# A change to a kernel

A Trainium2 kernel in raw Bass. Each change is traced through the code before it is run; then its result is given, and at the end why.

## The inputs

From the reference program:

~~~python
kernel_name = 'mk_cond_resid_d4_seqx_r8_c6db6d'
~~~

The reference program's inputs, by name, type and shape:

~~~text
x: float32 [8, 128, 512]
itok_B_1_7: int32 [8]
itok_Bx16_0_63: int32 [8, 16]
itok_B_207_1644: int32 [8]
itok_B_0_2: int32 [8]
pos_BxS: int32 [8, 128]
itok_B_0_7: int32 [8]
mask_BxS_bf1: bool [8, 128]
L0_cond_weight: float32 [512, 512]
L0_cond_bias: float32 [512]
L0_cond_lora_a_weights: float32 [8, 16, 512]
L0_cond_lora_b_weights: float32 [8, 512, 16]
L0_cond_scaling_factors: float32 [8]
L1_cond_Wq: float32 [4096, 512]
L1_cond_Wk: float32 [1024, 512]
L1_cond_Wv: float32 [1024, 512]
L1_cond_Wo: float32 [512, 4096]
L1_cond_q_norm_w: float32 [128]
L1_cond_k_norm_w: float32 [128]
L1_cond_k_cache: float32 [64, 32, 8, 128]
L1_cond_v_cache: float32 [64, 32, 8, 128]
L2_cond_W: float32 [512, 512]
L2_cond_lora_A: float32 [5, 512, 32]
L2_cond_lora_B_w: float32 [512, 32]
L3_cond_wq: float32 [512, 4096]
L3_cond_wk: float32 [512, 1024]
L3_cond_wv: float32 [512, 1024]
L3_cond_wo: float32 [4096, 512]
L3_cond_aq: float32 [8, 512, 16]
L3_cond_bq: float32 [8, 16, 4096]
L3_cond_ak: float32 [8, 512, 16]
L3_cond_bk: float32 [8, 16, 1024]
L3_cond_av: float32 [8, 512, 16]
L3_cond_bv: float32 [8, 16, 1024]
L3_cond_ao: float32 [8, 4096, 16]
L3_cond_bo: float32 [8, 16, 512]
~~~

## The kernel

This version passes the check below. Parts that the changes do not touch are left out, as marked.

~~~python
from contextlib import ExitStack
import numpy as np
import concourse.bass as bass
from concourse import mybir
F32 = mybir.dt.float32
F32R = mybir.dt.float32r
BF16 = mybir.dt.bfloat16
I32 = mybir.dt.int32
U8 = mybir.dt.uint8
ALU = mybir.AluOpType
ACT = mybir.ActivationFunctionType
AX = mybir.AxisListType
B, S, DM = 8, 128, 512
P = 128
CH = DM // P
HD = 128
G, HG = 8, 4
HALF = HD // 2
QW = HG * HD
KVW = 2 * HD
PAGES, PSIZE, NPP = 64, 32, 16
CACHE = NPP * PSIZE
CC = CACHE // P
KH = (CACHE + S) // 2
# ... lines 25 to 30 stand in the diff
FMAX = float(np.finfo(np.float32).max)
LORA_SCALING2 = 16 / 32
TWO_PI = 2.0 * float(np.pi)
# ... lines 34 to 38 left out
class DenseSems:
    def __init__(self, sem, layer):
# ... lines 41 to 49 left out
        self.x_added = sem(layer + "_x_added")
class AttnSems:
    def __init__(self, sem, layer):
# ... lines 53 to 55 left out
        self.wqkv_split = sem(layer + "_wqkv_split")
        self.wo_hi = sem(layer + "_wo_hi")
        self.wo_split = sem(layer + "_wo_split")
        self.ao_split = sem(layer + "_ao_split")
# ... lines 60 to 65 left out
        self.qk_lo = sem(layer + "_qk_lo")
# ... lines 67 to 70 left out
        self.q_done = sem(layer + "_q_done")
        self.kv_done = sem(layer + "_kv_done")
        self.pv_done = sem(layer + "_pv_done")
        self.masked = sem(layer + "_masked")
# ... lines 75 to 82 stand in the diff
        self.roped_done = sem(layer + "_roped_done")
        self.vc_hi = sem(layer + "_vc_hi")
        self.vc_lo = sem(layer + "_vc_lo")
# ... lines 86 to 93 stand in the diff
        self.tables = sem(layer + "_tables")
        self.kv_in = [sem(layer + "_kv_in0"), sem(layer + "_kv_in1")]
        self.ao_in = [sem(layer + "_ao_in0"), sem(layer + "_ao_in1")]
class Pair:
    def __init__(self, hi, lo):
        self.hi, self.lo = hi, lo
    def __getitem__(self, key):
        return Pair(self.hi[key], self.lo[key])
def build(nc, d, out):
    ctx = ExitStack()
    with ctx:
        def sb(name, shape, dt=F32):
            return ctx.enter_context(nc.sbuf_tensor(name, shape, dt))
        def pair(name, shape):
            return Pair(sb(name + "_hi", shape, F32R), sb(name + "_lo", shape, F32R))
        def ps(name, width=512):
            return ctx.enter_context(nc.psum_tensor(name, [P, width], F32))
        def sem(name):
            return ctx.enter_context(nc.semaphore(name))
# ... lines 113 to 119 stand in the diff
        v = pair("v", [P, 2, CC + 1, HD])
        kT = pair("kT", [P, CACHE + S])
        qT = pair("qT", [P, QW])
        oT = pair("oT", [P, QW])
        probs = sb("probs", [P, HG, CACHE + S])
        pT = pair("pT", [P, 3, QW])
        qkv = sb("qkv", [P, QW + KVW])
        rope_a = sb("rope_a", [P, QW + HD])
        squares = rope_a
        rope_b = sb("rope_b", [P, QW + HD])
        roped = sb("roped", [P, QW + HD])
        cos_q = sb("cos_q", [P, B, HD])
        sin_q = sb("sin_q", [P, B, HD])
        cos_k = sb("cos_k", [P, B, HD])
        sin_k = sb("sin_k", [P, B, HD])
# ... lines 135 to 141 stand in the diff
        low = sb("low", [64, 2, S])
        low3_all = sb("low3", [P, B, S])
# ... lines 144 to 150 stand in the diff
        freqs = sb("freqs", [P, 2, HALF])
        norm_w = qkv[:, DM:DM + 4 * HALF].rearrange("p (k e) -> p k e", e=HALF)
        norm_n = ao_st
        part_i = sb("part_i", [P, 1], I32)
        part_f = sb("part_f", [P, 1])
        sumsq = sb("sumsq", [P, HG + 1])
        rstd = sb("rstd", [P, 2, HG + 1])
        eps = sb("eps", [P, HG + 1])
        neg_half = sb("neg_half", [P, HG + 1])
        neg_max = sb("neg_max", [P, HG])
        denom = sb("denom", [P, HG])
# ... lines 162 to 168 left out
        tp = [ps("tp0"), ps("tp1")]
        sc = [ps("sc0", 1024), ps("sc1", 1024)]
        kcT_ps, qT_ps, kT_ps = sc[1][:, 512:1024], sc[1][:, 0:QW], sc[0][:, 512:512 + S]
        pT_ps = [tp[0][:], tp[1][:], sc[0][:, 0:512], tp[0][:], tp[1][:]]
        pq = ps("pq")
        pkv = ps("pkv")
# ... lines 175 to 179 left out
        ident_made, numbers_made, positions_made = (sem(n) for n in (
            "ident_made", "numbers_made", "positions_made"))
        pool_step, dve_step = sem("pool_step"), sem("dve_step")
# ... lines 183 to 189 stand in the diff
            nc.tensor.matmul(outp, left.hi, right.lo, start=False, stop=False)
            return nc.tensor.matmul(outp, left.lo, right.hi, start=False, stop=stop)
        D0, A1, D2, A3 = DenseSems(sem, "d0"), AttnSems(sem, "a1"), DenseSems(sem, "d2"), AttnSems(sem, "a3")
# ... lines 193 to 196 left out
        dense_at = {key: i for i, key in enumerate(dense_order)}
# ... lines 198 to 205 left out
        def cnt(g, b, k, c=0):
            return g * (k * B) + (k * b + c)
        def steps(eng, step):
            step(0, 0)
            with eng.Fori(0, G - 1) as g:
                for b in range(1, B + 1):
                    step(g, b)
            for b in range(1, B):
                step(G - 1, b)
        def is_last(g, b):
# ... lines 216 to 223 stand in the diff
            sp.dma_start(ids[:], d["ids"]).then_inc(ids_in, 16)
            sp.dma_start(wo_st[:], d["w0"]).then_inc(D0.w_in, 16)
# ... lines 226 to 228 left out
            def load_a(src, b, rank):
                sp.dma_start(lora_a[:, b % 2, :, 0:rank], src).then_inc(a_in[b % 2], 16)
            for b in range(2):
                load_a(d["a0"][ids0[b]], b, RANK0)
                sp.dma_start(lora_b[b][0:RANK0], d["b0"][ids0[b]]).then_inc(b_in[b], 16)
            sp.dma_start(x[:, 2:B, :], d["x"][:, 2:B, :]).then_inc(x_in[1], 16)
            sp.dma_start(small_i[:, 0:B], d["lens"].to_broadcast([P, B])).then_inc(const_in, 16)
            sp.dma_start(small_i[:, B:2 * B], d["pos3"]).then_inc(const_in, 16)
            sp.dma_start(freqs[:], d["freqs"].to_broadcast([P, 2, HALF])).then_inc(const_in, 16)
            sp.dma_start(norm_w, d["norms"].to_broadcast([P, 4, HALF])).then_inc(const_in, 16)
            sp.dma_start(bias_bc, d["bias"].to_broadcast([P, DM])).then_inc(const_in, 16)
            sp.dma_start(attn_u8, d["attn"].to_broadcast([P, B * S])).then_inc(const_in, 16)
# ... lines 241 to 244 left out
            for b in range(2, B):
# ... lines 246 to 248 left out
                sp.dma_start(lora_b[b % 2][0:RANK0], d["b0"][ids0[b]]).then_inc(b_in[b % 2], 16)
            sp.wait_ge(D0.w_split, CH)
            sp.dma_start(wo_st[:], d["wo1"][0]).then_inc(A1.wo_in, 16)
            sp.wait_ge(masks1_made, 1)
            def load_kv(g, b):
                row, group = b % B, g + b // B
# ... lines 255 to 258 left out
                for j in range(NPP):
                    sp.dma_start(kv_st[PSIZE * (j % PPC):PSIZE * (j % PPC + 1), b % 2, j // PPC, :],
                                 d["kv"][pages[j], group]).then_inc(A1.kv_in[b % 2], 16)
            def load_weights(A, wqkv_d, wo_d, g, row):
                if row == 3:
                    sp.wait_ge(A.wqkv_split, g * CH + CH)
                    sp.dma_start(wqkv_st[:], wqkv_d[g + 1]).then_inc(A.wqkv_in, 16)
                if row == 5:
                    sp.wait_ge(A.wo_split, g * CH + CH)
# ... lines 268 to 280 left out
            sp.wait_ge(A1.wqkv_split, CH * G)
            sp.dma_start(wqkv_st[:], d["wqkv3"][0]).then_inc(A3.wqkv_in, 16)
            sp.wait_ge(A1.wo_split, CH * G)
            sp.dma_start(wo_st[:], d["w2"]).then_inc(D2.w_in, 16)
            sp.wait_ge(A1.out_done, STEPS)
            sp.dma_start(lora_b[0][0:RANK2], d["b2"]).then_inc(b_in[0], 16)
# ... lines 287 to 289 left out
            sp.wait_ge(D2.w_split, CH)
            sp.dma_start(wo_st[:], d["wo3"][0]).then_inc(A3.wo_in, 16)
            ids3 = load_ids(nc, sp, ids[0:1, 2 * B:3 * B], B, 7)
            for b in range(B):
# ... lines 294 to 297 left out
                load_a(d["a3"][ids3[b]], b, 3 * RANK3)
            sp.wait_ge(b_zeroed, 1)
            def load_b(g, b):
                row, group = b % B, g + b // B
# ... lines 302 to 308 stand in the diff
                sp.dma_start(b_qkv[2 * RANK3:3 * RANK3, t, QW + HD:QW + KVW], d["bv3"][who, group])\
                  .then_inc(A3.kv_in[t], 16)
                if used:
                    sp.wait_ge(A3.ao_split, cnt(g, b - 2, 1, 1))
                sp.dma_start(ao_st[:, t, :], d["ao3"][who, group]).then_inc(A3.ao_in[t], 16)
            for b in range(B):
                load_b(0, b)
                load_weights(A3, d["wqkv3"], d["wo3"], 0, b)
            with sp.Fori(1, G - 1) as g:
# ... lines 318 to 322 left out
            for b in range(B):
                if b < 2:
                    sp.wait_ge(A3.out_done, STEPS)
                else:
                    sp.wait_ge(final_sum, b - 1)
                sp.dma_start(lora_b[b % 2][0:RANK3], d["bo3"][ids3[b]]).then_inc(b_in[b % 2], 16)
# ... lines 329 to 333 left out
        def _(pe):
# ... lines 335 to 338 left out
            def dense(D, rank, before):
                def flip(kind, b):
# ... lines 341 to 343 left out
                    if kind == "out":
                        pe.wait_ge(D.x_added, b + 1)
                    transposes([(tp[i % 2][:, c * S:(c + 1) * S], x[:, b, c * P:(c + 1) * P])
                                for c in range(CH)]).then_inc(D.t_done, 1)
                before()
                flip("in", 0)
                for b in range(B):
# ... lines 351 to 359 left out
                    if b == 0:
                        pe.wait_ge(D.w_split, CH)
                    if b >= 2:
                        pe.wait_ge(D.x_added, b - 1)
# ... lines 364 to 382 left out
            def attention(A, cached):
                nch = CC + 1 if cached else 1
                def flip_cached(g, b):
                    pe.wait_ge(A.kv_in[b % 2], g * (16 * NPP * B // 2) + 16 * NPP * (b // 2 + 1))
                    transposes([(kcT_ps[:, c * P:(c + 1) * P], kv_st[:, b % 2, c, 0:HD])
                                for c in range(CC)]).then_inc(A.kc_t, 1)
                def flip_qk(g, b):
                    pe.wait_ge(A.roped_done, cnt(g, b, 1, 1))
                    transposes([(kT_ps, roped[:, QW:QW + HD])]).then_inc(A.qk_t, 1)
                    transposes([(qT_ps[:, h * P:(h + 1) * P], roped[:, h * HD:(h + 1) * HD])
# ... lines 393 to 415 stand in the diff
                        last = nc.tensor.matmul(pq[:], low3[:, row, :], b_qkv[:, b % 2, 0:QW],
                                                start=False, stop=True)
                    last.then_inc(A.q_done, 1)
                def scores(g, b, heads):
                    first = isinstance(g, int) and g * B + b == 0
                    for h in heads:
                        q = qT[:, h * HD:(h + 1) * HD]
                        if cached:
                            if h >= 2:
                                pe.wait_ge(A.masked, cnt(g, b, HG, h - 1))
                            for i, (ql, kr) in enumerate(((q.hi, kT.hi), (q.hi, kT.lo), (q.lo, kT.hi))):
                                for t in range(2):
                                    last = nc.tensor.matmul(sc[h % 2][:, 512 * t:512 * t + KH], ql,
# ... lines 429 to 431 left out
                        else:
                            last = three(sc[0][:, h * S:(h + 1) * S], q, kT[:, CACHE:CACHE + S],
                                         True, True)
                    if not cached:
                        last.then_inc(A.score_done, 1)
                def project_out(g, b, heads):
                    if heads[0] == 0:
# ... lines 439 to 463 stand in the diff
                    transposes([(pT_ps[c][:, h * P:(h + 1) * P], probs[:, h, c * P:(c + 1) * P])
# ... lines 465 to 471 stand in the diff
                    pe.wait_ge(A.p_lo, cnt(g, b, nch, c + 1))
                    three(pq[:], v[:, b % 2, c if cached else CC], pT[:, c % 3], c == 0,
# ... lines 474 to 481 stand in the diff
                    pe.wait_ge(A.qk_lo, cnt(g, b, 2, 2))
                    pe.wait_ge(A.kc_lo, cnt(g, b, 1, 1))
                    scores(g, b, [0, 1])
                    if not last:
                        project_kv(g, b + 1)
                    scores(g, b, [2, 3])
                    if not last:
                        project_q(g, b + 1)
                        pe.wait_ge(A.masked, cnt(g, b, HG, HG))
# ... lines 491 to 493 left out
                    pe.wait_ge(A.norm_done, cnt(g, b, HG, HG))
                    for c in range(2):
                        flip_p(g, b, c)
                    for c in range(2, nch):
                        flip_p(g, b, c)
                        if c == nch - 1 and not last:
                            flip_qk(g, b + 1)
# ... lines 501 to 503 left out
                def step3(g, b):
                    first, last = isinstance(g, int) and g * B + b == 0, is_last(g, b)
# ... lines 506 to 528 stand in the diff
            def before2():
                pe.wait_ge(A1.x_added, STEPS)
            dense(D0, RANK0, before0)
            pe.wait_ge(D0.t_lo, 2 * B)
            pe.wait_ge(D0.x_added, B)
# ... lines 534 to 537 left out
            pe.wait_ge(D2.x_added, B)
            pe.wait_ge(D2.low_sb, B)
            for b in range(B):
                pe.wait_ge(a_in[b % 2], a3_count(b))
                if b >= 1:
                    pe.wait_ge(low3_sb, b + 1)
# ... lines 544 to 556 stand in the diff
            def copy(o, i, **kw):
                return nc.scalar.activation(o, i, ACT.Copy, **kw)
            def dense(D, rank, scale_of, A):
                def hi(kind, b):
                    i = dense_at[kind, b]
                    act.wait_ge(D.t_done, i + 1)
                    copy(xT.hi[:, :, b, :], tp[i % 2][:].rearrange("p (c s) -> p c s", c=CH))\
                        .then_inc(D.t_hi, 1)
                hi("in", 0)
# ... lines 566 to 582 left out
            def attention(A, cached):
                nch = CC + 1 if cached else 1
                def keys_hi(g, b):
                    act.wait_ge(A.kc_t, cnt(g, b, 1, 1))
                    copy(kT.hi[:, 0:CACHE], kcT_ps).then_inc(A.kc_hi, 1)
                def values_hi(g, b):
                    act.wait_ge(A.kv_in[b % 2], g * (16 * NPP * B // 2) + 16 * NPP * (b // 2 + 1))
                    copy(v.hi[:, b % 2, 0:CC, :], kv_st[:, b % 2, :, HD:KVW]).then_inc(A.vc_hi, 1)
                def take_kv(g, b):
# ... lines 592 to 606 stand in the diff
                    act.wait_ge(A.qk_t, cnt(g, b, 2, 2))
                    copy(qT.hi[:], qT_ps).then_inc(A.qk_hi, 1)
                def p_hi(g, b, c):
                    act.wait_ge(A.p_t, cnt(g, b, nch, c + 1))
                    copy(pT.hi[:, c % 3, :], pT_ps[c]).then_inc(A.p_hi, 1)
                def o_hi(g, b):
                    act.wait_ge(A.pv_done, cnt(g, b, nch, nch))
                    copy(oT.hi[:], pq[:]).then_inc(A.o_hi, 1)
                def exp(g, b, h):
                    act.wait_ge(A.masked, cnt(g, b, HG, h + 1))
                    p = probs[:, h, :] if cached else probs[:, h, 0:S]
                    nc.scalar.activation(p, p, ACT.Exp, bias=neg_max[:, h:h + 1], scale=-1.0,
                                         accum_out=denom[:, h:h + 1]).then_inc(A.exp_done, 1)
                def norm(g, b, h):
                    act.wait_ge(A.recip_done, cnt(g, b, HG, h + 1))
                    copy(probs[:, h, :], probs[:, h, :], scale=recip[:, h:h + 1])\
                        .then_inc(A.norm_done, 1)
                if cached:
# ... lines 625 to 634 stand in the diff
                    exp(g, b, 0)
                    exp(g, b, 1)
                    if not last:
                        take_kv(g, b + 1)
# ... lines 639 to 642 left out
                    norm(g, b, 2)
                    if not last:
# ... lines 645 to 651 stand in the diff
                        if c == 2 and not last:
                            values_hi(g, b + 1)
# ... lines 654 to 656 left out
                def step3(g, b):
                    last = is_last(g, b)
# ... lines 659 to 666 stand in the diff
                    o_hi(g, b)
                steps(act, step1 if cached else step3)
# ... lines 669 to 672 left out
            dense(D2, RANK2, lambda b: LORA_SCALING2, A3)
            for b in range(B):
                act.wait_ge(low3_done, b + 1)
# ... lines 676 to 681 stand in the diff
            count = [0]
            scored = dve.alloc_register("scored")
# ... lines 684 to 687 left out
            def split(src, dst, hi_sem, lo_sem, i):
                vec.tensor_copy(dst.hi, src).then_inc(hi_sem, 1)
                dve.wait_ge(hi_sem, i + 1)
                vec.tensor_tensor(dst.lo, src, dst.hi.bitcast(F32), ALU.subtract).then_inc(lo_sem, 1)
            def dense(D, with_bias, between):
# ... lines 693 to 695 left out
                def lo(kind, b):
                    i = dense_at[kind, b]
                    dve.wait_ge(D.t_hi, i + 1)
                    vec.tensor_tensor(xT.lo[:, :, b, :], tp[i % 2][:].rearrange("p (c s) -> p c s", c=CH),
                                      xT.hi[:, :, b, :].bitcast(F32), ALU.subtract).then_inc(D.t_lo, 1)
                lo("in", 0)
                for b in range(B):
# ... lines 703 to 710 left out
                    vec.tensor_tensor(x[:, b, :], x[:, b, :], sc[b % 2][:, 0:DM], ALU.add)\
                        .then_inc(D.x_added, 1)
# ... lines 713 to 721 left out
            def attention(A, cached):
# ... lines 723 to 726 left out
                def lo(dst, src, hi_sem, value, lo_sem):
                    dve.wait_ge(hi_sem, value)
                    vec.tensor_tensor(dst.lo, src, dst.hi.bitcast(F32), ALU.subtract)\
                       .then_inc(lo_sem, 1)
                def keys_lo(g, b):
                    lo(kT[:, 0:CACHE], kcT_ps, A.kc_hi, cnt(g, b, 1, 1), A.kc_lo)
                def qk_lo(g, b):
                    lo(kT[:, CACHE:CACHE + S], kT_ps, A.qk_hi, cnt(g, b, 2, 1), A.qk_lo)
                    lo(qT[:], qT_ps, A.qk_hi, cnt(g, b, 2, 2), A.qk_lo)
                def p_lo(g, b, c):
# ... lines 737 to 759 stand in the diff
                           .then_inc(A.roped_done, 1)
# ... lines 761 to 779 stand in the diff
                    for c in range(CH):
# ... lines 781 to 793 stand in the diff
                    if not isinstance(g, int):
                        dve.wait_ge(A.score_done, scored)
                        dve.reg_add(scored, scored, 1)
                    else:
                        dve.wait_ge(A.score_done, cnt(g, b, HG if cached else 1, h + 1))
                def least(g, b, h):
                    wait_scores(g, b, h)
                    halves = lambda t: t.rearrange("p (t k) -> p t k", t=2)
                    vec.tensor_tensor_reduce(
                        out=halves(probs[:, h, :]), in0=halves(sc[h % 2][:])[:, :, 0:KH],
                        in1=halves(mask1[:, b % B, :]), scale=rstd[:, b % 2, h:h + 1], scalar=FMAX,
                        op0=ALU.add, op1=ALU.min, accum_out=neg_max[:, h:h + 1]).then_inc(A.masked, 1)
                def recip_of(g, b, h):
                    dve.wait_ge(A.exp_done, cnt(g, b, HG, h + 1))
                    vec.reciprocal(recip[:, h:h + 1], denom[:, h:h + 1]).then_inc(A.recip_done, 1)
                def step1(g, b):
                    first, last = isinstance(g, int) and g * B + b == 0, is_last(g, b)
# ... lines 811 to 817 left out
                    for h in (2, 3):
                        recip_of(g, b, h)
# ... lines 820 to 825 stand in the diff
                    for c in range(nch):
                        p_lo(g, b, c)
                        if c == 2 and not last:
                            keys_lo(g, b + 1)
                    if not last:
                        qk_lo(g, b + 1)
# ... lines 832 to 834 left out
                def step3(g, b):
                    first, last = isinstance(g, int) and g * B + b == 0, is_last(g, b)
                    wait_scores(g, b, 0)
                    for h in range(HG):
                        vec.tensor_tensor_reduce(
                            out=probs[:, h, 0:S], in0=sc[0][:, h * S:(h + 1) * S],
                            in1=mask3[:, b % B, :], scale=-SCALE, scalar=FMAX, op0=ALU.add,
                            op1=ALU.min, accum_out=neg_max[:, h:h + 1]).then_inc(A.masked, 1)
                    dve.wait_ge(A.exp_done, cnt(g, b, HG, HG))
                    vec.reciprocal(recip[:], denom[:]).then_inc(A.recip_done, 1)
                    dve.wait_ge(A.recip_done, cnt(g, b, 1, 1))
                    p = probs[:, :, 0:S]
                    vec.tensor_tensor(p, p, recip[:].rearrange("p (h o) -> p h o", o=1)
                                      .to_broadcast([P, HG, S]), ALU.mult).then_inc(A.norm_done, 1)
                    if b == 6 and next_group(g):
                        wqkv_hi(g, b)
# ... lines 851 to 870 stand in the diff
                    dve.wait_ge(numbers_made, 2)
                    vec.tensor_copy(small_f[:, 0:2 * B], small_i[:])
                    vec.tensor_copy(key_f, key_i)
                    link(vec.tensor_scalar(norm_w[:, 0:2], norm_w[:, 0:2], -SCALE, None, ALU.mult))
                    vec.tensor_scalar(norm_n[:],
                                      norm_w.rearrange("p (t u) e -> p t u e", u=2)[:, :, 1, :],
                                      -1.0, None, ALU.mult)
                    link(vec.tensor_copy(part_f[:], part_i[:]))
                    vec.tensor_scalar(small_f[:, 2 * B:3 * B], small_f[:, 0:B], part_f[:, 0:1], None,
                                      ALU.add).then_inc(positions_made, 1)
# ... lines 881 to 887 left out
            def between2(b):
                first_split(A3)(b)
                if b == 0:
# ... lines 891 to 894 left out
                    vec.memset(low3, 0.0).then_inc(low3_sb, 1)
                    dve.wait_ge(A1.vc_lo, STEPS)
                    vec.memset(b_qkv, 0.0).then_inc(b_zeroed, 1)
# ... lines 898 to 904 left out
            for b in range(B):
                dve.wait_ge(final_sum, b + 1)
# ... lines 907 to 909 left out
        def _(pool):
# ... lines 911 to 916 left out
            def tables(A, pos, freq, normed):
                ang, turns, part, arg_s, arg_c = (scratch[:, i * DM:(i + 1) * DM] for i in range(5))
# ... lines 919 to 940 left out
                sin, cos = by_row(scratch[:, 0:DM]), by_row(scratch[:, DM:2 * DM])
# ... lines 942 to 955 left out
            def attention(A, cached):
                def split_values(g, b):
                    pool.wait_ge(A.vc_hi, cnt(g, b, 1, 1))
                    dst = v[:, b % 2, 0:CC, :]
                    gp.tensor_tensor(dst.lo, kv_st[:, b % 2, :, HD:KVW], dst.hi.bitcast(F32),
                                     ALU.subtract).then_inc(A.vc_lo, 1)
                def split_v(g, b):
                    pool.wait_ge(A.v_hi, cnt(g, b, 1, 1))
                    dst = v[:, b % 2, CC, :]
                    gp.tensor_tensor(dst.lo, qkv[:, QW + HD:QW + KVW], dst.hi.bitcast(F32),
# ... lines 966 to 983 stand in the diff
                        gp.tensor_tensor(r, r, neg_half[:], ALU.pow).then_inc(A.scale_done, 1)
                        pool.wait_ge(A.rope_b, cnt(g, b, 1, 1))
                        pool.wait_ge(A.rope_parts, cnt(g, b, 1, 1))
                        gp.tensor_tensor(roped[:], rope_a[:], rope_b[:], ALU.add).then_inc(rope_sum, 1)
                        pool.wait_ge(rope_sum, cnt(g, b, 1, 1))
                        gp.tensor_tensor(roped[:, QW:QW + HD], roped[:, QW:QW + HD],
# ... lines 990 to 999 stand in the diff
                    if not is_last(g, b):
                        prepare(g, b + 1)
                    if b == B:
                        for c in range(CH):
                            pool.wait_ge(A.wo_hi, g * CH + CH + c + 1)
                            gp.tensor_tensor(wo.lo[:, c], wo_st[:, c], wo.hi[:, c].bitcast(F32),
                                             ALU.subtract).then_inc(A.wo_split, 1)
                    if b == 6 and next_group(g):
                        for c in range(CH):
                            pool.wait_ge(A.wqkv_hi, g * CH + CH + c + 1)
                            gp.tensor_tensor(wqkv.lo[:, c], wqkv_st[:, c], wqkv.hi[:, c].bitcast(F32),
                                             ALU.subtract).then_inc(A.wqkv_split, 1)
                steps(pool, step)
            gp.memset(ident[:], 0.0).then_inc(ident_made, 1)
# ... lines 1014 to 1024 left out
            gp.affine_select(out=mask3, in_=mask3, compare_op=ALU.is_ge, fill=0.0, base=0,
                             pattern=[[0, B], [-1, S]], channel_multiplier=1).then_inc(masks3_made, 1)
            tables(A3, small_f[:, B:2 * B], freqs[:, 1, :], False)
            attention(A3, False)
def load_ids(nc, eng, src, n, most):
    _, values = nc.values_load_multi_w_load_instructions(
        src, engines=[eng.engine], min_val=0, max_val=most,
# ... lines 1032 to 1044 left out
        return np.concatenate(parts, axis=3)
# ... lines 1046 to 1094 left out
~~~

## The check

Each version is built for the chip and then run in the instruction-level simulator with its race detector on. The run must end, and the outputs must be finite and agree with the reference within bounds. A version can fail by a data race, a semaphore race, a deadlock, NaN or inf, wrong values, a read of memory that it has not written, or a refusal by the build. The simulator fills memory that was never written with NaN and refuses most reads of bytes that still belong to an earlier tile.

## Change 1, to the kernel above

~~~diff
--- before.py
+++ after.py
@@ -25,6 +25,8 @@
 PPC = P // PSIZE
 STEPS = G * B
 RANK0, RANK2, RANK3 = 16, 32, 16
+OW = DM + RANK3
+OH = OW // 2
 SCALE = 1.0 / float(np.sqrt(HD))
 EPS = 1e-6
 NEG1 = -1e30
@@ -75,8 +77,8 @@
         self.exp_done = sem(layer + "_exp_done")
         self.recip_done = sem(layer + "_recip_done")
         self.norm_done = sem(layer + "_norm_done")
-        self.qkv_sb = sem(layer + "_qkv_sb")
-        self.squared = sem(layer + "_squared")
+        self.q_sb = sem(layer + "_q_sb")
+        self.kv_sb = sem(layer + "_kv_sb")
         self.summed = sem(layer + "_summed")
         self.rope_parts = sem(layer + "_rope_parts")
         self.scale_done = sem(layer + "_scale_done")
@@ -86,8 +88,6 @@
         self.v_hi = sem(layer + "_v_hi")
         self.v_lo = sem(layer + "_v_lo")
         self.rope_b = sem(layer + "_rope_b")
-        self.ao_done = sem(layer + "_ao_done")
-        self.low_added = sem(layer + "_low_added")
         self.o_hi = sem(layer + "_o_hi")
         self.o_lo = sem(layer + "_o_lo")
         self.x_added = sem(layer + "_x_added")
@@ -113,7 +113,8 @@
         x = sb("x", [P, B, DM])
         xT = pair("xT", [P, CH, B, S])
         wqkv = pair("wqkv", [P, CH, QW + KVW])
-        wo = pair("wo", [P, CH, DM])
+        wo_ao = pair("wo", [P, CH, OW])
+        wo, ao = wo_ao[:, :, 0:DM], wo_ao[:, :, DM:OW]
         wqkv_st = sb("wqkv_st", [P, CH, QW + KVW])
         wo_st = sb("wo_st", [P, CH, DM])
         kv_st = sb("kv_st", [P, 2, CC, KVW])
@@ -135,7 +136,7 @@
         mask = sb("mask", [P, B * (CACHE + S) // 2])
         mask1 = mask[:].bitcast(BF16).rearrange("p (b k) -> p b k", b=B)
         mask3 = mask[:, 0:B * S].rearrange("p (b k) -> p b k", b=B)
-        o_low = mask[0:RANK3, B * S:2 * B * S].rearrange("p (b k) -> p b k", b=B)
+        o_low = mask[:, B * S:B * (S + RANK3)].rearrange("p (b k) -> p b k", b=B)
         ident = sb("ident", [P, P])
         lora_a = sb("lora_a", [P, 2, CH, 3 * RANK3])
         lora_b = [roped[:, 0:DM], qkv[:, 0:DM]]
@@ -144,7 +145,6 @@
         low3 = low3_all[0:64]
         b_qkv = kv_st[0:64].rearrange("p t c w -> p t (c w)")[:, :, 0:QW + KVW]
         ao_st = sb("ao_st", [P, 2, HG * RANK3])
-        ao = pair("ao", [P, HG * RANK3])
         small_i = sb("small_i", [P, 2 * B], I32)
         small_f = sb("small_f", [P, 3 * B])
         lora_scale = sb("lora_scale", [RANK0, B])
@@ -183,7 +183,7 @@
         masks1_made, masks3_made = sem("masks1_made"), sem("masks3_made")
         low3_done, low3_sb, b_zeroed = sem("low3_done"), sem("low3_sb"), sem("b_zeroed")
         ao_hi, scale_step, rope_sum = sem("ao_hi"), sem("scale_step"), sem("rope_sum")
-        final_sum = sem("final_sum")
+        final_t, final_low, final_sum = sem("final_t"), sem("final_low"), sem("final_sum")
         x_final, out_stored = sem("x_final"), sem("out_stored")
         def three(outp, left, right, start, stop):
             nc.tensor.matmul(outp, left.hi, right.hi, start=start, stop=False)
@@ -216,8 +216,6 @@
             return isinstance(g, int) and g * B + b == STEPS - 1
         def next_group(g):
             return not isinstance(g, int) or g < G - 1
-        ROPE_PARTS1C, ROPE_PARTS3C = [(0, QW, cos_q), (QW, HD, cos_k)], [(0, QW + HD, cos_q)]
-        ROPE_PARTS1S, ROPE_PARTS3S = [(0, QW, sin_q), (QW, HD, sin_k)], [(0, QW + HD, sin_q)]
         block = ctx.enter_context(nc.Block())
         @block.sync
         def _(sp):
@@ -302,7 +300,7 @@
                 used = not (isinstance(g, int) and g * B + b < 2)
                 t, who = b % 2, ids3[row]
                 if used:
-                    sp.wait_ge(A3.q_done, cnt(g, b - 2, 1, 1))
+                    sp.wait_ge(A3.kv_done, cnt(g, b - 2, 1, 1))
                 sp.dma_start(b_qkv[0:RANK3, t, 0:QW], d["bq3"][who, group]).then_inc(A3.kv_in[t], 16)
                 sp.dma_start(b_qkv[RANK3:2 * RANK3, t, QW:QW + HD], d["bk3"][who, group])\
                   .then_inc(A3.kv_in[t], 16)
@@ -393,23 +391,29 @@
                                 for h in range(HG)]).then_inc(A.qk_t, 1)
                 def project_kv(g, b):
                     row = b % B
-                    if not (isinstance(g, int) and g * B + b < 3):
+                    bank = pkv if cached else tp[1]
+                    if not (isinstance(g, int) and g * B + b < 3) and cached:
                         pe.wait_ge(A.x_added, cnt(g, b, 1, -2))
+                    if not (isinstance(g, int) and g * B + b < 1) and not cached:
+                        pe.wait_ge(A.v_hi, cnt(g, b, 1))
                     for c in range(CH):
-                        if row == 0:
+                        if row == 0 and cached:
                             pe.wait_ge(A.wqkv_split, g * CH + CH * (b // B) + c + 1)
-                        last = three(pkv[:, 0:KVW], xT[:, c, row], wqkv[:, c, QW:QW + KVW], c == 0,
+                        last = three(bank[:, 0:KVW], xT[:, c, row], wqkv[:, c, QW:QW + KVW], c == 0,
                                      cached and c == CH - 1)
                     if not cached:
-                        pe.wait_ge(A.kv_in[b % 2], g * (48 * B // 2) + 48 * (b // 2 + 1))
-                        last = nc.tensor.matmul(pkv[:, 0:KVW], low3[:, row, :],
+                        last = nc.tensor.matmul(bank[:, 0:KVW], low3[:, row, :],
                                                 b_qkv[:, b % 2, QW:QW + KVW], start=False, stop=True)
                     last.then_inc(A.kv_done, 1)
                 def project_q(g, b):
                     row = b % B
                     if not (isinstance(g, int) and g * B + b < 2):
                         pe.wait_ge(A.o_lo, cnt(g, b, 1, -1))
+                    if not cached:
+                        pe.wait_ge(A.kv_in[b % 2], g * (48 * B // 2) + 48 * (b // 2 + 1))
                     for c in range(CH):
+                        if row == 0 and not cached:
+                            pe.wait_ge(A.wqkv_split, g * CH + CH * (b // B) + c + 1)
                         last = three(pq[:], xT[:, c, row], wqkv[:, c, 0:QW], c == 0,
                                      cached and c == CH - 1)
                     if not cached:
@@ -439,25 +443,30 @@
                         if b % B == 0:
                             pe.wait_ge(A.wo_split, g * CH + CH * (b // B + 1))
                         pe.wait_ge(A.o_lo, cnt(g, b, 1, 1))
-                        if isinstance(g, int) and g * B + b + 2 >= STEPS:
+                        if not cached:
+                            pe.wait_ge(A.ao_split, cnt(g, b, 1, 1))
+                            if not (isinstance(g, int) and g * B + b == 0):
+                                pe.wait_ge(A.x_added, cnt(g, b, 1))
+                        elif isinstance(g, int) and g * B + b + 2 >= STEPS:
                             pe.wait_ge(A.v_hi, STEPS)
                             if is_last(g, b):
                                 pe.wait_ge(A.x_added, STEPS - 1)
                         else:
                             pe.wait_ge(A.v_hi, cnt(g, b, 1, 3))
                     for h in heads:
-                        last = three(pkv[:], oT[:, h * HD:(h + 1) * HD], wo[:, h], h == 0,
-                                     h == HG - 1)
+                        o = oT[:, h * HD:(h + 1) * HD]
+                        if cached:
+                            last = three(pkv[:], o, wo[:, h], h == 0, h == HG - 1)
+                        else:
+                            for i, (ol, wr) in enumerate(((o.hi, wo_ao.hi), (o.hi, wo_ao.lo),
+                                                          (o.lo, wo_ao.hi))):
+                                for t, bank in enumerate((pkv, sc[1][:, 512:1024])):
+                                    last = nc.tensor.matmul(bank[:, 0:OH], ol,
+                                                            wr[:, h, t * OH:(t + 1) * OH],
+                                                            start=(h == 0 and i == 0),
+                                                            stop=(h == HG - 1 and i == 2))
                     if heads[-1] == HG - 1:
                         last.then_inc(A.out_done, 1)
-                def low_out(g, b):
-                    pe.wait_ge(A.ao_split, cnt(g, b, 1, 1))
-                    if not (isinstance(g, int) and g * B + b == 0):
-                        pe.wait_ge(A.low_added, cnt(g, b, 1))
-                    for h in range(HG):
-                        last = three(tp[1][0:RANK3, 0:S], ao[:, h * RANK3:(h + 1) * RANK3],
-                                     oT[:, h * HD:(h + 1) * HD], h == 0, h == HG - 1)
-                    last.then_inc(A.ao_done, 1)
                 def flip_p(g, b, c):
                     if c >= 3:
                         pe.wait_ge(A.p_lo, cnt(g, b, nch, c - 2))
@@ -465,7 +474,7 @@
                                 for h in range(HG)]).then_inc(A.p_t, 1)
                 def times_v(g, b, c):
                     if c == 0:
-                        pe.wait_ge(A.qkv_sb, 2 * STEPS if is_last(g, b) else cnt(g, b, 2, 4))
+                        pe.wait_ge(A.q_sb, STEPS if is_last(g, b) else cnt(g, b, 1, 2))
                         pe.wait_ge(A.v_lo, cnt(g, b, 1, 1))
                         if cached:
                             pe.wait_ge(A.vc_lo, cnt(g, b, 1, 1))
@@ -474,8 +483,10 @@
                           c == nch - 1).then_inc(A.pv_done, 1)
                 if cached:
                     flip_cached(0, 0)
-                project_kv(0, 0)
+                    project_kv(0, 0)
                 project_q(0, 0)
+                if not cached:
+                    project_kv(0, 0)
                 flip_qk(0, 0)
                 def step1(g, b):
                     first, last = isinstance(g, int) and g * B + b == 0, is_last(g, b)
@@ -506,23 +517,19 @@
                     pe.wait_ge(A.qk_lo, cnt(g, b, 2, 2))
                     scores(g, b, range(HG))
                     if not last:
+                        project_q(g, b + 1)
                         project_kv(g, b + 1)
-                        project_q(g, b + 1)
                     if not first:
                         project_out(g, b - 1, [0, 1])
                     pe.wait_ge(A.norm_done, cnt(g, b, 1, 1))
                     flip_p(g, b, 0)
+                    if not last:
+                        flip_qk(g, b + 1)
                     if not first:
                         project_out(g, b - 1, [2, 3])
-                    if not last:
-                        flip_qk(g, b + 1)
-                    if not first:
-                        low_out(g, b - 1)
                     times_v(g, b, 0)
                 steps(pe, step1 if cached else step3)
                 project_out(G - 1, B - 1, range(HG))
-                if not cached:
-                    low_out(G - 1, B - 1)
             def before0():
                 pe.wait_ge(ident_made, 2)
                 pe.wait_ge(x_in[0], 16)
@@ -544,13 +551,18 @@
                 low_rank(lora_a[:, b % 2, :, 0:3 * RANK3], 3 * RANK3, b).then_inc(low3_done, 1)
             pe.wait_ge(low3_sb, B + 1)
             attention(A3, False)
-            pe.wait_ge(A3.low_added, STEPS)
             pe.wait_ge(A3.x_added, STEPS)
+            for b in range(B):
+                if b >= 2:
+                    pe.wait_ge(final_low, b - 1)
+                nc.tensor.matmul(tp[b % 2][0:RANK3, 0:S], o_low[:, b, :], ident[:], start=True,
+                                 stop=True, is_transpose=True).then_inc(final_t, 1)
             for b in range(B):
                 if b >= 2:
                     pe.wait_ge(x_final, b - 1)
                 pe.wait_ge(b_in[b % 2], bo_count(b))
-                nc.tensor.matmul(sc[b % 2][:, 0:DM], o_low[:, b, :], lora_b[b % 2][0:RANK3],
+                pe.wait_ge(final_low, b + 1)
+                nc.tensor.matmul(sc[b % 2][:, 0:DM], low3[0:RANK3, b, :], lora_b[b % 2][0:RANK3],
                                  start=True, stop=True).then_inc(final_sum, 1)
         @block.scalar
         def _(act):
@@ -592,15 +604,12 @@
                     if not (isinstance(g, int) and g * B + b == 0):
                         act.wait_ge(A.v_lo, cnt(g, b, 1))
                     act.wait_ge(A.kv_done, cnt(g, b, 1, 1))
-                    copy(qkv[:, QW:QW + KVW], pkv[:, 0:KVW]).then_inc(A.qkv_sb, 1)
-                    copy(v.hi[:, b % 2, CC, :], pkv[:, HD:KVW]).then_inc(A.v_hi, 1)
+                    bank = pkv if cached else tp[1]
+                    copy(qkv[:, QW:QW + KVW], bank[:, 0:KVW]).then_inc(A.kv_sb, 1)
+                    copy(v.hi[:, b % 2, CC, :], bank[:, HD:KVW]).then_inc(A.v_hi, 1)
                 def take_q(g, b):
                     act.wait_ge(A.q_done, cnt(g, b, 1, 1))
-                    copy(qkv[:, 0:QW], pq[:]).then_inc(A.qkv_sb, 1)
-                def square(g, b):
-                    act.wait_ge(A.qkv_sb, cnt(g, b, 2, 2))
-                    nc.scalar.activation(squares[:], qkv[:, 0:QW + HD], ACT.Square,
-                                         scale=1.0 / float(np.sqrt(HD))).then_inc(A.squared, 1)
+                    copy(qkv[:, 0:QW], pq[:]).then_inc(A.q_sb, 1)
                 def qk_hi(g, b):
                     act.wait_ge(A.qk_t, cnt(g, b, 2, 1))
                     copy(kT.hi[:, CACHE:CACHE + S], kT_ps).then_inc(A.qk_hi, 1)
@@ -625,10 +634,10 @@
                     keys_hi(0, 0)
                     values_hi(0, 0)
                     act.wait_ge(A.tables, 3)
-                take_kv(0, 0)
+                    take_kv(0, 0)
                 take_q(0, 0)
-                if cached:
-                    square(0, 0)
+                if not cached:
+                    take_kv(0, 0)
                 qk_hi(0, 0)
                 def step1(g, b):
                     last = is_last(g, b)
@@ -645,7 +654,6 @@
                         take_q(g, b + 1)
                     norm(g, b, 3)
                     if not last:
-                        square(g, b + 1)
                         keys_hi(g, b + 1)
                     for c in range(nch):
                         p_hi(g, b, c)
@@ -659,8 +667,8 @@
                     for h in range(HG):
                         exp(g, b, h)
                     if not last:
+                        take_q(g, b + 1)
                         take_kv(g, b + 1)
-                        take_q(g, b + 1)
                     p_hi(g, b, 0)
                     if not last:
                         qk_hi(g, b + 1)
@@ -676,6 +684,9 @@
                 act.wait_ge(low3_sb, b + 1)
                 copy(low3[0:3 * RANK3, b, :], pkv[0:3 * RANK3, 0:S]).then_inc(low3_sb, 1)
             attention(A3, False)
+            for b in range(B):
+                act.wait_ge(final_t, b + 1)
+                copy(low3[0:RANK3, b, :], tp[b % 2][0:RANK3, 0:S]).then_inc(final_low, 1)
         @block.vector
         def _(dve):
             vec = nc.vector
@@ -737,23 +748,33 @@
                     lo(pT[:, c % 3, :], pT_ps[c], A.p_hi, cnt(g, b, nch, c + 1), A.p_lo)
                 def o_lo(g, b):
                     lo(oT[:], pq[:], A.o_hi, cnt(g, b, 1, 1), A.o_lo)
+                def norm_sums(g, b):
+                    dve.wait_ge(A.kv_sb, cnt(g, b, 1, 1))
+                    dve.wait_ge(A.q_sb, cnt(g, b, 1, 1))
+                    for h in range(HG + 1):
+                        part = qkv[:, h * HD:(h + 1) * HD]
+                        vec.tensor_tensor_reduce(
+                            out=squares[:, h * HD:(h + 1) * HD], in0=part, in1=part, scale=1.0 / HD,
+                            scalar=0.0, op0=ALU.mult, op1=ALU.add, accum_out=sumsq[:, h:h + 1])\
+                           .then_inc(A.summed, 1)
                 def rope(g, b):
                     row = b % B
+                    def product(dst, src, at, table, lo, hi, n):
+                        view = lambda t, a: t[:, at:at + n * HD].rearrange(
+                            "p (h e) -> p h e", e=HD)[:, :, a:a + hi - lo]
+                        return vec.tensor_tensor(view(dst, lo), view(qkv, src),
+                                                 table[:, row:row + 1, lo:hi]
+                                                 .to_broadcast([P, n, hi - lo]), ALU.mult)
                     if cached:
-                        dve.wait_ge(A.squared, cnt(g, b, 1, 1))
-                        vec.tensor_reduce(sumsq[:], squares[:].rearrange("p (h e) -> p h e", e=HD), AX.X,
-                                          ALU.add).then_inc(A.summed, 1)
-                        dve.wait_ge(A.summed, cnt(g, b, 1, 1))
+                        dve.wait_ge(A.summed, cnt(g, b, HG + 1, HG + 1))
+                        product(rope_a, 0, 0, cos_q, 0, HD, HG)
+                        product(rope_a, 0, QW, cos_k, 0, HD, 1).then_inc(A.rope_parts, 1)
                     else:
-                        dve.wait_ge(A.qkv_sb, cnt(g, b, 2, 2))
-                    for at, width, cos in ROPE_PARTS1C if cached else ROPE_PARTS3C:
-                        n = width // HD
-                        last = vec.tensor_tensor(
-                            rope_a[:, at:at + width].rearrange("p (h e) -> p h e", e=HD),
-                            qkv[:, at:at + width].rearrange("p (h e) -> p h e", e=HD),
-                            cos[:, row:row + 1, :].to_broadcast([P, n, HD]), ALU.mult)
-                    last.then_inc(A.rope_parts, 1)
-                    if not cached:
+                        dve.wait_ge(A.q_sb, cnt(g, b, 1, 1))
+                        product(rope_a, 0, 0, cos_q, 0, HD, HG)
+                        product(rope_b, 0, 0, sin_q, HALF, HD, HG)
+                        dve.wait_ge(A.kv_sb, cnt(g, b, 1, 1))
+                        product(rope_a, 0, QW, cos_q, 0, HD, 1).then_inc(A.rope_parts, 1)
                         dve.wait_ge(A.rope_parts, cnt(g, b, 1, 1))
                         dve.wait_ge(A.rope_b, cnt(g, b, 1, 1))
                         vec.tensor_tensor(roped[:], rope_a[:], rope_b[:], ALU.add)\
@@ -761,19 +782,22 @@
                 def add_x(g, b):
                     dve.wait_ge(A.out_done, cnt(g, b, 1, 1))
                     row = b % B
-                    vec.tensor_tensor(x[:, row, :], x[:, row, :], pkv[:], ALU.add)\
-                       .then_inc(A.x_added, 1)
-                def add_low(g, b):
-                    dve.wait_ge(A.ao_done, cnt(g, b, 1, 1))
-                    row = b % B
-                    vec.tensor_tensor(o_low[:, row, :], o_low[:, row, :], tp[1][0:RANK3, 0:S],
-                                      ALU.add).then_inc(A.low_added, 1)
+                    if cached:
+                        last = vec.tensor_tensor(x[:, row, :], x[:, row, :], pkv[:], ALU.add)
+                    else:
+                        vec.tensor_tensor(x[:, row, 0:OH], x[:, row, 0:OH], pkv[:, 0:OH], ALU.add)
+                        vec.tensor_tensor(x[:, row, OH:DM], x[:, row, OH:DM],
+                                          sc[1][:, 512:512 + DM - OH], ALU.add)
+                        last = vec.tensor_tensor(o_low[:, row, :], o_low[:, row, :],
+                                                 sc[1][:, 512 + DM - OH:512 + OH], ALU.add)
+                    last.then_inc(A.x_added, 1)
                 def split_ao(g, b):
                     t = b % 2
                     dve.wait_ge(A.ao_in[t], g * (16 * B // 2) + 16 * (b // 2 + 1))
-                    vec.tensor_copy(ao.hi[:], ao_st[:, t, :]).then_inc(ao_hi, 1)
+                    src = ao_st[:, t, :].rearrange("p (h r) -> p h r", r=RANK3)
+                    vec.tensor_copy(ao.hi, src).then_inc(ao_hi, 1)
                     dve.wait_ge(ao_hi, cnt(g, b, 1, 1))
-                    vec.tensor_tensor(ao.lo[:], ao_st[:, t, :], ao.hi[:].bitcast(F32), ALU.subtract)\
+                    vec.tensor_tensor(ao.lo, src, ao.hi.bitcast(F32), ALU.subtract)\
                        .then_inc(A.ao_split, 1)
                 def wo_hi(g, b):
                     dve.wait_ge(A.wo_in, g * 16 + 32)
@@ -781,13 +805,14 @@
                         vec.tensor_copy(wo.hi[:, c], wo_st[:, c]).then_inc(A.wo_hi, 1)
                 def wqkv_hi(g, b):
                     dve.wait_ge(A.wqkv_in, g * 16 + 32)
-                    dve.wait_ge(A.q_done, cnt(g, B, 1))
+                    dve.wait_ge(A.q_done if cached else A.kv_done, cnt(g, B, 1))
                     for c in range(CH):
                         vec.tensor_copy(wqkv.hi[:, c], wqkv_st[:, c]).then_inc(A.wqkv_hi, 1)
                 dve.wait_ge(A.tables, 3)
                 dve.reg_mov(scored, HG + 1 if cached else 2)
                 if cached:
                     keys_lo(0, 0)
+                    norm_sums(0, 0)
                 rope(0, 0)
                 qk_lo(0, 0)
                 def wait_scores(g, b, h):
@@ -820,6 +845,7 @@
                     if b == 6 and next_group(g):
                         wqkv_hi(g, b)
                     if not last:
+                        norm_sums(g, b + 1)
                         rope(g, b + 1)
                     if not first:
                         add_x(g, b - 1)
@@ -851,20 +877,16 @@
                     if not last:
                         rope(g, b + 1)
                     p_lo(g, b, 0)
+                    if not last:
+                        qk_lo(g, b + 1)
                     if not first:
                         add_x(g, b - 1)
-                    if not last:
-                        qk_lo(g, b + 1)
-                    if not first:
-                        add_low(g, b - 1)
                     split_ao(g, b)
                     if b == B:
                         wo_hi(g, b)
                     o_lo(g, b)
                 steps(dve, step1 if cached else step3)
                 add_x(G - 1, B - 1)
-                if not cached:
-                    add_low(G - 1, B - 1)
             def between0(b):
                 first_split(A1)(b)
                 if b == 0:
@@ -966,18 +988,23 @@
                                      ALU.subtract).then_inc(A.v_lo, 1)
                 def rope(g, b):
                     row = b % B
-                    pool.wait_ge(A.qkv_sb, cnt(g, b, 2, 2))
-                    for at, width, sin in ROPE_PARTS1S if cached else ROPE_PARTS3S:
-                        n = width // HD
-                        src = qkv[:, at:at + width].rearrange("p (h e) -> p h e", e=HD)
-                        dst = rope_b[:, at:at + width].rearrange("p (h e) -> p h e", e=HD)
+                    if cached:
+                        pool.wait_ge(A.kv_sb, cnt(g, b, 1, 1))
+                    pool.wait_ge(A.q_sb, cnt(g, b, 1, 1))
+                    for at, n, sin in ((0, HG, sin_q), (QW, 1, sin_k if cached else sin_q)):
+                        if not cached and at == QW:
+                            pool.wait_ge(A.kv_sb, cnt(g, b, 1, 1))
+                        src = qkv[:, at:at + n * HD].rearrange("p (h e) -> p h e", e=HD)
+                        dst = rope_b[:, at:at + n * HD].rearrange("p (h e) -> p h e", e=HD)
                         for lo, hi in ((0, HALF), (HALF, HD)):
+                            if not cached and at == 0 and lo:
+                                continue
                             last = gp.tensor_tensor(
                                 dst[:, :, lo:hi], src[:, :, HALF - lo:HALF - lo + HALF],
                                 sin[:, row:row + 1, lo:hi].to_broadcast([P, n, HALF]), ALU.mult)
                     last.then_inc(A.rope_b, 1)
                     if cached:
-                        pool.wait_ge(A.summed, cnt(g, b, 1, 1))
+                        pool.wait_ge(A.summed, cnt(g, b, HG + 1, HG + 1))
                         r = rstd[:, b % 2, :]
                         gp.tensor_tensor(r, sumsq[:], eps[:], ALU.add).then_inc(scale_step, 1)
                         pool.wait_ge(scale_step, cnt(g, b, 1, 1))
@@ -990,10 +1017,13 @@
                                          r[:, HG:HG + 1].to_broadcast([P, HD]), ALU.mult)\
                           .then_inc(A.roped_done, 1)
                 def prepare(g, b):
-                    split_v(g, b)
+                    if cached:
+                        split_v(g, b)
                     rope(g, b)
                     if cached:
                         split_values(g, b)
+                    else:
+                        split_v(g, b)
                 pool.wait_ge(A.tables, 3)
                 prepare(0, 0)
                 def step(g, b):
~~~

### Trace

1. The diff in order.
- Constants: OW = 528, OH = 264.
- Semaphores: `qkv_sb`, `squared`, `ao_done`, `low_added` go; `q_sb`, `kv_sb`, `final_t`, `final_low` come.
- Buffers: `wo_ao` [P,4,528] holds `wo` (columns 0:512) and `ao` (512:528). `o_low` becomes mask columns 1024:1152 on all partitions. The `ao` pair and the ROPE_PARTS lists go.
- Sync: `load_b` waits `kv_done`.
- PE: layer 3 K/V projects into `tp[1]`, Q before KV; the output projection fills `pkv` and `sc[1][:, 512:1024]`; `low_out` goes; `flip_qk` is earlier; a final transpose loop is added.
- ACT: `square` goes, `take_q` precedes `take_kv` in layer 3, and final copies to `low3` are added.
- DVE: `norm_sums`, `product`, a three-part `add_x`, strided `split_ao`, `qk_lo` before `add_x`.
- Pool: split waits, half of the q sine product dropped in layer 3, `split_v` after `rope`.

2. Semaphore count and space. Each AttnSems loses four and gains two, twice; two finals are added, so the net is −2. The `ao` pair's 64 columns move into `wo_ao` (4×16 extra), so SBUF is level.

3. Output columns. Bank 0 takes `wr[:, h, 0:264]`, bank 1 takes 264:528, which is 248 columns of `wo` and 16 of `ao`. `add_x` reads `pkv[:, 0:264]`, `sc[1][:, 512:760]` (512+512−264 = 760) and `[760:776]` for `o_low`. Widths 264, 248, 16 match. Each bank gets `start=(h == 0 and i == 0)` once, and 264 fp32 fit one 2 KiB bank. The Trainium skill says that a starting matmul clears bits only over its own bank, so the two open groups do not disturb each other; `flip_p` (`tp[0]`) and `flip_qk` (`sc[0]` second bank, `sc[1]` first bank) lie elsewhere. Closed.

4. Does anything else own `sc[1][:, 512:1024]` in layer 3? `kcT_ps` is used only when cached, and scores use `sc[0][:, 0:512]`. The dense layers' visible output is `sc[b % 2][:, 0:DM]`. Reuse from step to step: `pe.wait_ge(A.x_added, cnt(g, b, 1))`; for output step 1 this is 1, for (3,4) it is 28, for step 63 it is 63: every earlier `add_x`. The increment sits on the third add of an in-order engine. Closed.

5. Is `ao`, a single buffer, overwritten while PE reads it? DVE step b runs `add_x(g, b - 1)`, which waits `out_done` for b−1, and then `split_ao(g, b)`. PE's output for b waits `ao_split` b+1. At b = 8, `wo_hi` also follows `add_x(g, 7)`, and Pool's `wo.lo` waits `wo_hi`. The columns of `wo` and `ao` are disjoint. Closed.

6. `tp[1]` for K/V. Writes for step n wait `A.v_hi` ≥ n, and ACT makes `kv_sb` then `v_hi`, both reading the bank, so both reads of step n−1 are over. `pT_ps[0]` is `tp[0]`, the only chunk in layer 3. First use: PE has waited `low3_sb` ≥ B+1 and `D2.x_added`; the waits of lines 534 to 537 that could cover D2's last flips are left out. The xT data produced by those flips is needed by the projections in any case.

7. `pq`. `project_q(b+1)` waits `o_lo` for b−1; `times_v(b)` waits `q_sb` ≥ 8g+b+2, that is `take_q(b+1)`; the last step uses STEPS. `kv_sb` need not be included, because KV is not in `pq`. Closed.

8. Can `take_q(b+1)`, now ahead of `take_kv` and its `v_lo` wait, overwrite `qkv` still being read? It follows `exp(b)`, which needs `masked`, hence scores, `qk_lo`, `roped_done(b)`. DVE's roped add waits both `rope_parts` and `rope_b`, so DVE and Pool have read q and k. The V part is guarded by `v_lo` in `take_kv`. Closed.

9. `rope_b` has two writers in layer 3. Pool writes half 0:64 of each q head and both halves of k. DVE's `product(rope_b, 0, 0, sin_q, HALF, HD, HG)` writes 64:128 from source 0:64 with table 64:128, exactly the skipped case. DVE reads after `rope_parts` (its own later increment) and `rope_b`. Pool's next write waits `q_sb(b+1)`, which by step 8 follows roped(b). Closed.

10. Cached norms. `norm_sums` makes five increments; waits are `cnt(g, b, 5, 5)`: 5 first, 320 at step 63. The value is the sum of q²/128, as the removed Square with scale 1/√128 gave. `squares` aliases `rope_a`: DVE overwrites it after Pool's roped(b) sum, because DVE's own `least(b)` has needed scores(b). The product waits `summed`. `sumsq` is read by Pool before `roped_done`. Closed.

11. Weights in layer 3. Q now comes first, and at row 0 waits `wqkv_split` chunk by chunk, so KV finds all four ready. `wqkv_hi` at b = 6 waits `kv_done` ≥ 8(g+1), the KV of row 7, which PE issues in step 6 before waiting for norm. `kv_in` is awaited in `project_q`, ahead of both uses of `b_qkv`; for b = 8 it is 192g+240, the next group's first load. `load_b` reuses a slot after `kv_done`, now the later reader. Closed.

12. Deadlock in step3. PE: scores, Q, KV of b+1, half output b−1, norm wait, `flip_p`, `flip_qk(b+1)`, second half, `times_v`. DVE: norm, rope(b+1), `p_lo`, `qk_lo(b+1)`, `add_x(b-1)`, `split_ao`, `o_lo`. ACT: exps, `take_q`, `take_kv`, `p_hi`, `qk_hi`, `o_hi`. `qk_lo(b+1)` needs only `flip_qk`, which now precedes the second half on PE; `add_x` needs the second half. The first half needs `x_added` of b−2, from DVE step b−1. Pool gives `rope_b` before `split_v`, and `v_lo(b)` was made a step earlier. No cycle.

13. The tail. PE waits `x_added` STEPS, then transposes `o_low[:, b, :]` [128,16] against `ident` into `tp[b % 2][0:16, 0:128]`, all fp32. Slot reuse waits `final_low` ≥ b−1, the copy of b−2. ACT copies into `low3[0:16, b]`, whose A3 readers precede on PE. The last matmul contracts 16 rows with `lora_b`, after `final_low` ≥ b+1 and `b_in`. Shapes and order hold.

14. Who clears `o_low` on partitions 16:128 before the first add? The clearing lines are left out. If they name `o_low` the new view is covered; if they spell the old slice, partitions 16:128 would hold old mask bytes. The range 1024:1152 is clear of `mask3` (0:1024). Left open, with no printed fault.

15. Forecast: no printed line shows a fault. The riskiest new access is the output group in `sc[1]`'s second bank, closed by `pe.wait_ge(A.x_added, cnt(g, b, 1))` and `add_x` before `split_ao`. The residue is the unseen clearing of `o_low`. A pass is expected.

Verdict before the run: it passes the check (chance of passing: 80 in 100).

### Result

The version passed the check.

## Why change 1 passed

A near version failed with a data race:

~~~text
RaceCondition: Single-core race (core 0)
WRITE(kv_st) without proper synchronization with prior op READ(kv_st) which is PE instruction #7210, but this WRITE is only synchronized with PE instructions through #7197. The current op is SDMA packets on HWDGE queue of SP (qSPDynamicHW) engines 0,1,2,3,4,5,6,7,8,9,10,11,12,13,14,15 (#1103 on engine 0).
Prior Instruction I-6989 :  PE Matmult out=[dt.float32@tp1_set:[[512, 128], [1, 256]]] in=[dt.float32@kv_st_set+512:[[2048, 64], [1, 256]], dt.float32@low3_set:[[1024, 64], [1, 128]]] start_tensor_calc=False stop_tensor_calc=True tile_size=(64, 128) tile_position=(0, 0)  update:S[a3_kv_done]++1
[cut]
~~~

From that version to this one:

~~~diff
--- before.py
+++ after.py
@@ -301,5 +301,5 @@
                 t, who = b % 2, ids3[row]
                 if used:
-                    sp.wait_ge(A3.q_done, cnt(g, b - 2, 1, 1))
+                    sp.wait_ge(A3.kv_done, cnt(g, b - 2, 1, 1))
                 sp.dma_start(b_qkv[0:RANK3, t, 0:QW], d["bq3"][who, group]).then_inc(A3.kv_in[t], 16)
                 sp.dma_start(b_qkv[RANK3:2 * RANK3, t, QW:QW + HD], d["bk3"][who, group])\
@@ -806,5 +806,5 @@
                 def wqkv_hi(g, b):
                     dve.wait_ge(A.wqkv_in, g * 16 + 32)
-                    dve.wait_ge(A.q_done, cnt(g, B, 1))
+                    dve.wait_ge(A.q_done if cached else A.kv_done, cnt(g, B, 1))
                     for c in range(CH):
                         vec.tensor_copy(wqkv.hi[:, c], wqkv_st[:, c]).then_inc(A.wqkv_hi, 1)
~~~

The easiest break was Q and KV swapping places on PE in layer 3. In the passing kernel `project_kv` came before `project_q`. MATMULs complete in program order, as the Trainium skill states for TensorE, so `q_done` implied that KV had read `b_qkv` and `wqkv` as well. After the swap `q_done` fires first, and of the two only `kv_done` covers the last reader.

The near version kept `sp.wait_ge(A3.q_done, cnt(g, b - 2, 1, 1))` before refilling `b_qkv`, a view of `kv_st`. Its message shows that refill, an SP DMA write, against PE instruction #7210. That instruction reads `kv_st_set+512`, 256 wide, with `low3`, and increments `a3_kv_done`: the low-rank matmul that ends `project_kv`. The write was ordered only through #7197, 13 earlier. That equals KV's 12 `three` matmuls plus this one, so #7197 is likely Q's last matmul.

In this version `sp.wait_ge(A3.kv_done, cnt(g, b - 2, 1, 1))` closes that. The other differing line, `dve.wait_ge(A.q_done if cached else A.kv_done, cnt(g, B, 1))`, guards `wqkv.hi` against the same early signal. A race there was not shown by the message; that line alone was not run. The deciding rule, that a DMA or another engine that overwrites a buffer read by PE must be ordered after PE's last reader, comes from the message and the code.

On a chip. No chip run of this version is shown, and a pass in the simulator leaves that open.

The trace in hindsight. The forecast was right. Step 11 decided it: it says KV now follows Q, that `load_b` reuses a slot after `kv_done`, "now the later reader", and that `wqkv_hi` waits `kv_done` ≥ 8(g+1). These recount: cnt(g, B, 1) is 8g+8, and `kv_in` at b = 8 is 192g+240. The other counts hold too: −2 semaphores, 760 and 776, 28 at (3,4), 320 sums.

Step 15 ranked the `sc[1]` output group as the riskiest access, while the near run broke at step 11's place. Step 14 rested on the left-out clearing of `o_low`, and step 6 partly on left-out waits. The pass settles both for the simulator.

To carry over. When two reads of a shared operand buffer swap order on PE, recheck each wait that frees the buffer, for DMA refills and engine overwrites alike, and make it follow the semaphore of the reader that is now last.
